# A change to a kernel

A Trainium2 kernel in raw Bass. Each change is traced through the code before it is run; then its result is given, and at the end why.

## The inputs

From the reference program:

~~~python
kernel_name = 'mk_early_fusion_d2_tok_img256_r4_e532ba'
~~~

The reference program's inputs, by name, type and shape:

~~~text
x: float32 [4, 64, 128, 64]
txt: float32 [4, 77, 64]
L0_tok_W: float32 [64, 1152]
L0_attn_Wq: float32 [64, 64]
L0_attn_bq: float32 [64]
L0_attn_Wk: float32 [64, 64]
L0_attn_bk: float32 [64]
L0_attn_Wv: float32 [64, 64]
L0_attn_bv: float32 [64]
L0_attn_Wg: float32 [64, 192]
L0_attn_bg: float32 [192]
L0_attn_input_bias: float32 [64]
L0_attn_norm_scale: float32 [64]
L0_ffn_Wr: float32 [64, 8]
L0_ffn_br: float32 [8]
L0_ffn_W1: float32 [8, 64, 64]
L0_ffn_b1: float32 [8, 64]
L0_ffn_g1: float32 [8, 64]
L0_ffn_be1: float32 [8, 64]
L0_ffn_m1: float32 [8, 64]
L0_ffn_v1: float32 [8, 64]
L0_ffn_W2: float32 [8, 64, 64]
L0_ffn_b2: float32 [8, 64]
L0_ffn_g2: float32 [8, 64]
L0_ffn_be2: float32 [8, 64]
L0_ffn_m2: float32 [8, 64]
L0_ffn_v2: float32 [8, 64]
L0_ffn_Wo: float32 [8, 64, 64]
L0_ffn_bo: float32 [8, 64]
L1_attn_W_in: float32 [256, 64]
L1_attn_conv_w: float32 [128, 4]
L1_attn_conv_b: float32 [128]
L1_attn_W_xproj: float32 [80, 128]
L1_attn_W_dt: float32 [128, 16]
L1_attn_b_dt: float32 [128]
L1_attn_A_log: float32 [128, 32]
L1_attn_D: float32 [128]
L1_attn_W_out: float32 [64, 128]
L1_attn_W_ff1: float32 [32, 64]
L1_attn_b_ff1: float32 [32]
L1_attn_W_ff2: float32 [64, 32]
L1_attn_b_ff2: float32 [64]
L1_ffn_attention_mask: float32 [8, 1, 1, 1024]
L1_ffn_wr: float32 [64, 1]
L1_ffn_br: float32 [1]
L1_ffn_w1: float32 [64, 256]
L1_ffn_b1: float32 [256]
L1_ffn_w2: float32 [256, 64]
L1_ffn_b2: float32 [64]
~~~

## The kernel

This version passes the check below. Parts that the changes do not touch are left out, as marked.

~~~python
import math
from contextlib import ExitStack
import numpy as np
import concourse.bass as bass
from concourse import mybir
F32 = mybir.dt.float32
BF16 = mybir.dt.bfloat16
ALU = mybir.AluOpType
ACT = mybir.ActivationFunctionType
AX_X = mybir.AxisListType.X
B, C, T, V = 4, 64, 128, 64
D = 64
PATCH, STRIDE, PAD = 16, 8, 8
NP_ = (T + PAD - PATCH) // STRIDE + 1
NF = PATCH // 2 + 1
assert PATCH == 2 * STRIDE and T == NP_ * STRIDE
RH = STRIDE // 2
TXT = 77
TOK = V * NP_
S = TOK + TXT
NPAIR = B // 2
L = 16
NC = -(-S // L)
SP = NC * L
NG = 3
G = SP // NG
CG = NC // NG
HC = 64 // L
E = 8
DI, DS, DTR, KC = 128, 32, 16, 4
NSEG = B * NG
NRING = 4
DB = 32
NQ = DB // (128 // DS)
NSTEP = DI // (128 // DS) // 2
NJ = DI // DB
HM = 32
HF = 256
KEEP = max(1, int(0.5 * S)) - 1
NT = -(-S // 128)
LAST = S - 128 * (NT - 1)
LASTP = SP - 128 * (NT - 1)
RMS_SCALE = 2.0 ** -30
EDGE = 2.0 ** -7
SQS = 3.0 ** -0.5
assert G <= 512 and NC % NG == 0 and SP == NG * G
OG = 7
NOG = -(-D // OG)
WEIGHTS = [("Wq", 128), ("Wk", 128), ("Wv", 128), ("Wi", 128), ("Wf", 128), ("Wo", 128), ("Wr", E), ("ebias", 128),
           ("Win", 2 * DI), ("XB", 128), ("XC", 128), ("XD", 128), ("WdtT", DI), ("WoutT", 2 * 128), ("FF1", 128),
           ("FF2", 128), ("wr", 2 * 128), ("w1", 2 * HF), ("w2", 2 * D), ("ident", 128), ("ones", 128),
           ("cmask", HC), ("hmask", 2), ("eyes", DS), ("eyes8", E), ("after", 128), ("order", NT), ("b2row", D), ("brow", E), ("A_log", DS),
           ("cwrow", KC * DI), ("ysel", NQ * DB), ("cols", 17)]
EXPERTS = [("E1", E * 128), ("E2", E * 128), ("E3", E * 128)]
COLS = ["bq", "bk", "bv", "bi", "bf", "bo", "ib", "ns", "br", "conv_b", "b_dt", "Dm", "ff1b", "ff2b", "b1a", "b1b", "b_dt_low"]
BN = ["b1", "b2", "g1", "g2", "be1", "be2", "m1", "m2", "v1", "v2"]
def places(sizes):
    at, out = 0, {}
    for name, n in sizes:
        out[name] = (at, n)
        at += n
    return out, at
def build(nc, x, txt, wdft, wts, wexp, bn, out, dbg=None):
    lay, nw = places(WEIGHTS)
    elay, ne = places(EXPERTS)
    with ExitStack() as ctx:
        def sb(name, shape, dt=F32):
            return ctx.enter_context(nc.sbuf_tensor(name, shape, dt))
        sems = {}
        def s(name):
            if name not in sems:
                sems[name] = ctx.enter_context(nc.semaphore(name))
            return sems[name]
        PS = ctx.enter_context(nc.psum_tensor("PS", [128, 8, 512], F32))
        W_ = sb("weights", [128, nw])
        def w(name):
            a, n = lay[name]
            return W_[:, a:a + n]
        def col(name):
            a = lay["cols"][0] + COLS.index(name)
            return W_[:, a:a + 1]
        H = sb("hidden", [128, NPAIR, SP])
        pool_ = sb("pair_arrays", [128, 10, NPAIR, SP])
# ... lines 84 to 100 left out
        dram_decay = nc.dram_tensor("decay_rows", [NPAIR, 2, D * NC], F32, kind="Internal").ap()
# ... lines 102 to 108 left out
        WV = [P4, P8]
        ve, dfw, hr = P1, P5, P6
        DBC = big[:, 0:NPAIR * D * NC].rearrange("p (a n) -> p a n", a=NPAIR)
        UM = big[:, NPAIR * D * NC:].rearrange("p (a n) -> p a n", a=NPAIR)
# ... lines 113 to 120 left out
        INTER_BANKS = (4, 5, 0, 1, 2, 3)
        CB = 512 // (2 * L)
        IB = -(-(NC - 1) // CB)
        NL = NPAIR * L
        EW = big[:, 0:ne]
        def ew(name, e):
            a = elay[name][0] + e * 128
            return EW[:, a:a + 128]
        def twin(a, i):
            return a.rearrange("p a t -> p (a t)")[:, i * NPAIR * G:(i + 1) * NPAIR * G].rearrange("p (a t) -> p a t", a=NPAIR)
# ... lines 131 to 136 left out
                   for i in range(2)]
        wTb = P5[:, 1, 0:SP // 2].bitcast(BF16)
        wT = P5[:, 0, :]
        pick8 = big[:, ne:ne + E * 64].bitcast(BF16)
        tstart = [min(128 * j, SP - 128) for j in range(NT)]
        def batch_array(i, b):
            return big[:, (4 * i + b) * SP:(4 * i + b + 1) * SP]
        assert 16 * SP <= 2 * NPAIR * D * NC
        B4, C4 = (pool_[:, a:a + 2].rearrange("p s a t -> p (s a t)") for a in (1, 3))
        def b4(seg):
            return B4[:, (seg % B) * SP + (seg // B) * G:(seg % B) * SP + (seg // B + 1) * G]
        def c4(seg):
            return C4[:, (seg % B) * SP + (seg // B) * G:(seg % B) * SP + (seg // B + 1) * G]
        pick = Wt[0:3 * DB, 0:NQ * 64].bitcast(BF16)
        win_tap = Wt[:, NQ * 64:NQ * 64 + KC * DI]
        stack_own = sb("spread_rows", [128, 2, NJ * G])
        stack = [[a.rearrange("p (j t) -> p j t", j=NJ) for a in two]
                 for two in ((stack_own[:, 0], stack_own[:, 1]),
                             (P1.rearrange("p a t -> p (a t)")[:, 0:NJ * G], P10.rearrange("p a t -> p (a t)")[:, 0:NJ * G]))]
        rest = [[m.rearrange("p a t -> p (a t)")[:, (NJ + i) * G:(NJ + i + 1) * G] for i in range(2)] for m in (P1, P10)]
        moved = Wt[:, 1024:1024 + 2 * G].rearrange("p (h t) -> p h t", h=2)
        order = (0, 3, 1, 2)
        def shared(t):
            return t % 4 == 3
        def inputs_to(t):
            return t - t % 4 + order.index(t % 4) + 1
        def own_to(t):
            return t + 1 - (t + 1) // 4
        def high(a):
            return a.bitcast(BF16).rearrange("p (t two) -> p t two", two=2)[:, :, 1]
        diagD = sb("D_diagonal", [128, 128])
        work = pool_[:, 5:9].rearrange("p s a t -> p (s a t)")
        dlo = [P10.rearrange("p a t -> p (a t)")[:, i * 2 * G:(i + 1) * 2 * G].rearrange("p (b t) -> p b t", b=2) for i in range(2)]
        def soft(i, k):
            a = (i * 2 + k % 2 if i < 2 else 2 + i) * B * G
            return work[:, a:a + B * G].rearrange("p (b t) -> p b t", b=B)
        def pair_of(i, p):
            return big[:, (4 * i + 2 * p) * SP:(4 * i + 2 * p + 2) * SP].rearrange("q (b t) -> q b t", b=2)
        def ring(i):
            n = 2 * NRING * G
            return [work[:, i * n:(i + 1) * n].rearrange("p (c h t) -> p c h t", c=NRING, h=2)[:, c] for c in range(NRING)]
        hbuf, hcbuf, bx = ring(0), ring(1), ring(2)
        carry = sb("scan_carry", [128, B * DS])
        CARRIED = (NG - 1) * B * NSTEP
        STACKED = 16 * 2 * 3 * NJ
        def at(i, seg):
            a = (4 * i + seg % B) * SP + (seg // B) * G
            return big[:, a:a + G]
        def at_k(i, k):
            return big[:, 4 * i * SP:4 * (i + 1) * SP].rearrange("p (b t) -> p b t", b=B)[:, :, k * G:(k + 1) * G]
        TOK_BANKS = ((0, 1, 2), (3, 6, 7), (4, 5, 6), (7, 0, 1))
        wrow = [(P5, P6)[b // 2][:, b % 2] for b in range(B)]
        hid = [P7, P8, P9, P10]
        RES = big[:, 0:B * NT * D].rearrange("p (b j d) -> p b j d", b=B, j=NT)
        beats = [big[:, 4096 + i * 640:4096 + i * 640 + SP // 2].bitcast(BF16) for i in range(3)]
        later = Wt[:, 0:SP]
        ROWS = [(128, [(b, 4 * i + j) for j in range(4)]) for b in range(B) for i in range(2)] + \
               [(LAST, [(b, NT - 1) for b in range(B)])]
        RANK_BANKS = (3, 6)
        RESID = [(p, j, nj, n) for p in range(NPAIR) for j, nj, n in ((0, 4, 128), (4, 4, 128), (NT - 1, 1, LAST))]
        groups = [(p, k) for p in range(NPAIR) for k in range(NG)]
        NGR = len(groups)
        def cols(k):
            return slice(k * G, (k + 1) * G)
        def half(b):
            return slice(64 * (b % 2), 64 * (b % 2) + 64)
        def block_pieces(b, h):
            b0, b1, b2 = TOK_BANKS[b]
            return [(b0, 1, 0, 7), (b1, 0, 7, 8), (b2, 0, 15, 1)] if h else [(b0, 0, 0, 8), (b1, 0, 8, 8)]
        def chunks(a):
            return a.rearrange("p (c r) -> p c r", r=L)
        def stepper(eng, name):
            n = [0]
            def step(ins):
                n[0] += 1
                ins.then_inc(s(name), 1)
                eng.wait_ge(s(name), n[0])
            return step
        def seq_of(e):
            return e * 128, min(128, SP - e * 128)
        def ln_mean(pe, n, g):
            p, k = groups[g]
            if g >= 2:
                pe.wait_ge(s("ln_centred"), NGR * (n - 1) + g - 1)
            nc.tensor.matmul(PS[:, g % 2, 0:G], w("ones"), H[:, p, cols(k)], start=True, stop=True).then_inc(s("ln_mean"), 1)
        def ln_var(pe, n, g, sq):
            p, k = groups[g]
            pe.wait_ge(s("ln_sq"), NGR * (n - 1) + g + 1)
            if g >= 2:
                pe.wait_ge(s("ln_ln"), NGR * (n - 1) + g - 1)
            nc.tensor.matmul(PS[:, 2 + g % 2, 0:G], w("ones"), sq[:, p, cols(k)], start=True, stop=True).then_inc(s("ln_var"), 1)
        def ln_square(act, n, g, xc, sq):
            p, k = groups[g]
            act.wait_ge(s("ln_centred"), NGR * (n - 1) + g + 1)
            nc.scalar.activation(sq[:, p, cols(k)], xc[:, p, cols(k)], ACT.Square).then_inc(s("ln_sq"), 1)
        def ln_log(act, n, g, rs):
            p, k = groups[g]
            act.wait_ge(s("ln_var"), NGR * (n - 1) + g + 1)
            nc.scalar.activation(rs[:, p, cols(k)], PS[:, 2 + g % 2, 0:G], ACT.Ln, bias=EPS5, scale=1.0 / D).then_inc(s("ln_ln"), 1)
        def ln_root(act, n, gs, rs):
            act.wait_ge(s("ln_ln"), NGR * (n - 1) + gs[-1] + 1)
            for g in gs:
                p, k = groups[g]
                nc.scalar.activation(rs[:, p, cols(k)], rs[:, p, cols(k)], ACT.Exp, scale=-0.5).then_inc(s("ln_rs"), 1)
        def ln_centre(dve, n, g, xc):
            p, k = groups[g]
            dve.wait_ge(s("ln_mean"), NGR * (n - 1) + g + 1)
            nc.vector.scalar_tensor_tensor(xc[:, p, cols(k)], PS[:, g % 2, 0:G], -1.0 / D, H[:, p, cols(k)],
                                           ALU.mult, ALU.add).then_inc(s("ln_centred"), 1)
        def ln_scale(dve, n, g, xc, rs):
            p, k = groups[g]
            dve.wait_ge(s("ln_rs"), NGR * (n - 1) + g + 1)
            nc.vector.tensor_tensor(xc[:, p, cols(k)], xc[:, p, cols(k)], rs[:, p, cols(k)], ALU.mult).then_inc(s("ln_out"), 1)
        def ln_pe(pe, n, ready, sq):
            for g in range(NGR + 1):
                if g < NGR:
                    ready(g)
                    ln_mean(pe, n, g)
                if g >= 1:
                    ln_var(pe, n, g - 1, sq)
        def ln_act(act, n, xc, sq, rs):
            for g in range(NGR + 1):
                if g < NGR:
                    ln_square(act, n, g, xc, sq)
                if g >= 1:
                    ln_log(act, n, g - 1, rs)
            ln_root(act, n, range(NGR), rs)
        def ln_dve(dve, n, xc, rs):
            for g in range(NGR):
                ln_centre(dve, n, g, xc)
            for g in range(NGR):
                ln_scale(dve, n, g, xc, rs)
        block = ctx.enter_context(nc.Block())
        @block.sync
        def _(sp):
# ... lines 272 to 292 left out
            sp.dma_start(EW, wexp).then_inc(s("experts_in"), 16)
            for seg in range(NSEG):
                sp.wait_ge(s("rest_ready"), seg + 1)
                if seg == 1:
# ... lines 297 to 299 left out
                if seg >= 2:
                    sp.wait_ge(s("x_spread"), NSTEP * (seg - 1))
                    sp.wait_ge(s("dt_spread"), NSTEP * (seg - 1))
                for a in range(2):
                    for part, rows in enumerate((at(1 + a, seg), rest[a][0], rest[a][1])):
# ... lines 305 to 307 left out
            for x_, (n, members) in enumerate(ROWS):
                b, j = members[0]
                sp.wait_ge(s("rows_ready"), x_ + 1)
                if n == 128:
                    sp.dma_start(out[b, 128 * j:128 * (j + 4), :].rearrange("(j p) d -> p j d", p=128),
                                 RES[:, b, j:j + 4, :]).then_inc(s("out_done"), 16)
                else:
                    sp.dma_start(out[:, 128 * j:S, :].rearrange("b p d -> p b d"), RES[0:n, :, j, :]).then_inc(s("out_done"), 16)
            sp.wait_ge(s("out_done"), 16 * len(ROWS))
        @block.tensor
        def _(pe):
# ... lines 319 to 324 left out
            def tokens_pe(b):
                pe.wait_ge(s(f"x_in{b}"), 32)
                for i, (m0, nm) in enumerate(((0, 8), (8, 8), (NP_, 1))):
                    if nm == 1:
                        pe.wait_ge(s("x_pad"), b + 1)
                    for q in range(RH):
                        last = nc.tensor.matmul(PS[:, TOK_BANKS[b][i], 0:nm * V], Wtok[:, q].rearrange("p h o -> p (h o)"),
                                                xs[:, b, m0:m0 + nm, q, :], start=(q == 0), stop=(q == RH - 1))
                last.then_inc(s("tok_ps"), 1)
# ... lines 334 to 391 left out
            def turn(u):
                p, (t0, n) = u // NT, seq_of(u % NT)
                if u >= 2:
                    pe.wait_ge(s("rows_ev"), u - 1)
                nc.tensor.transpose(PS[0:n, 6 + u % 2, 0:128], ve[:, p, t0:t0 + n], w("ident"))
                nc.tensor.transpose(PS[0:n, 6 + u % 2, 128:256], k_[:, p, t0:t0 + n], w("ident")).then_inc(s("rows_ps"), 1)
            def chunks_of(x_):
                i = x_ % IB
                return range(1 + i * CB, min(1 + (i + 1) * CB, NC))
# ... lines 401 to 433 left out
            for x_ in range(NPAIR * IB):
                for c in chunks_of(x_):
                    if x_ >= 2 or c not in early_chunks:
                        inter(x_, c)
            pe.wait_ge(s("inter_moved"), NPAIR * IB)
# ... lines 439 to 444 left out
            def ready2(g):
                pe.wait_ge(s("mlstm_out"), g + 1)
# ... lines 447 to 460 left out
            NX = NG * E
            def layer1(n):
                if n >= 1:
                    pe.wait_ge(s("h1_ev"), n)
                for p in range(NPAIR):
                    last = nc.tensor.matmul(PS[:, 2 + p, 0:G], ew("E1", n % E), P1[:, p, cols(n // E)],
                                            start=True, stop=True)
                last.then_inc(s("l1_ps"), 1)
            def layer2(n):
                pe.wait_ge(s("h1_ev"), n + 1)
                if n >= 1:
                    pe.wait_ge(s("h2_ev"), n)
                for p in range(NPAIR):
                    last = nc.tensor.matmul(PS[:, 4 + p, 0:G], ew("E2", n % E), twin(h1b, n % 2)[:, p, :],
                                            start=True, stop=True)
                last.then_inc(s("l2_ps"), 1)
            def spread_weight(n):
                if n >= 2:
                    pe.wait_ge(s("hw_ready"), n - 1)
                nc.tensor.matmul(PS[:, 6 + n % 2, 0:G], pick8[:, (n % E) * 128:(n % E + 1) * 128], wTb[:, cols(n // E)],
                                 start=True, stop=True).then_inc(s("spread_w"), 1)
            def layer3(n):
                k, e = n // E, n % E
                pe.wait_ge(s("hw_ready"), n + 1)
                if e == 0 and k >= 1:
                    pe.wait_ge(s("ffn_out"), k)
                for p in range(NPAIR):
                    last = nc.tensor.matmul(PS[:, p, 0:G], ew("E3", e), twin(hwb, n % 2)[:, p, :],
                                            start=(e == 0), stop=False)
                    if e == E - 1:
                        pe.wait_ge(s("bias_weights"), 1)
                        last = nc.tensor.matmul(PS[:, p, 0:G], w("ebias"), wT[:, cols(k)], start=False, stop=True)
                last.then_inc(s("l3_ps"), 1)
# ... lines 494 to 503 left out
            def ready3(g):
                pe.wait_ge(s("ffn_out"), g % NG + 1)
                if g == 0:
                    pe.wait_ge(s("ffn_out"), NG)
            ln_pe(pe, 3, ready3, P2)
            pe.wait_ge(s("win_ready"), 1)
            def in_proj(u):
# ... lines 511 to 517 left out
                for j in reversed(range(KC)):
                    back = KC - 1 - j
                    skip = back if k == 0 else 0
                    for b2 in range(2):
                        last = nc.tensor.matmul(PS[:, bank + b2, skip:G], win_tap[64 * b2:64 * b2 + 64, j * DI:(j + 1) * DI],
# ... lines 523 to 529 left out
            def u_of(u, b2):
                return batch_array(0, 2 * (u % NPAIR) + b2)[:, cols(u // NPAIR)]
# ... lines 532 to 545 left out
            def steps_of(u):
                bank = 4 * (u % 2)
                pe.wait_ge(s("dlo_ev"), u + 1)
                for b2 in range(2):
                    last = nc.tensor.matmul(PS[:, bank + b2, 0:G], w("WdtT"), dlo[u % 2][:, b2, :], start=True, stop=True)
                last.then_inc(s("dt_ps"), 1)
                pe.wait_ge(s("b_ev"), u + 1)
                for b2 in range(2):
                    last = nc.tensor.matmul(PS[:, bank + 2 + b2, 0:G], w("XC"), u_of(u, b2), start=True, stop=True)
                last.then_inc(s("c_ps"), 1)
            for u in range(NPAIR * NG):
                in_proj(u)
            for u in range(NPAIR * NG):
                low_rank(u)
                if u:
                    steps_of(u - 1)
            steps_of(NPAIR * NG - 1)
            pe.wait_ge(s("pick_ready"), 1)
            pe.wait_ge(s("dt_abs"), NPAIR * NG)
            pe.wait_ge(s("dt_relu"), NPAIR * NG)
            pe.wait_ge(s("c_ev"), NPAIR * NG)
            pe.wait_ge(s("diag_ready"), 1)
            def spread_input(t):
                seg, i = t // NSTEP, t % NSTEP
                if i == 0 and t % 4 == 0:
                    pe.wait_ge(s(f"stack_in{seg % 2}"), STACKED * (seg // 2 + 1))
                if t % 4 == 0 and t:
                    pe.wait_ge(s("b_used"), own_to(t - 2))
                elif t % 4 == 3:
                    pe.wait_ge(s("b_used"), own_to(t - 3))
                elif t % 4 == 1:
                    pe.wait_ge(s("x_moved"), t // 4 + 1)
                elif t:
                    pe.wait_ge(s("b_used"), own_to(t - 1))
                for h in range(2):
                    last = nc.tensor.matmul(PS[:, 2 + h, 0:G], pick[:, (i // 2) * 128:(i // 2 + 1) * 128],
                                            high(stack[seg % 2][1][0:3 * DB, 2 * (i % 2) + h]), start=True, stop=True)
                last.then_inc(s("x_spread"), 1)
            def spread_step(t):
                seg, i = t // NSTEP, t % NSTEP
                if t >= 2:
                    pe.wait_ge(s("scanned"), 2 * (t - 1))
                for h in range(2):
                    last = nc.tensor.matmul(PS[:, 4 + 2 * (t % 2) + h, 0:G], pick[:, (i // 2) * 128:(i // 2 + 1) * 128],
                                            high(stack[seg % 2][0][0:3 * DB, 2 * (i % 2) + h]), start=True, stop=True)
                last.then_inc(s("dt_spread"), 1)
            def start_y(seg):
                if seg >= 2:
                    pe.wait_ge(s("ys_ready"), seg - 1)
                nc.tensor.matmul(PS[:, seg % 2, 0:G], diagD[:, :], at(0, seg), start=True, stop=False,
                                 skip_group_check=True)
            def add_y(t):
                seg, i = t // NSTEP, t % NSTEP
                if i == 0:
                    start_y(seg)
                pe.wait_ge(s("hc_ready"), t + 1)
                for h in range(2):
                    r = DB * (2 * (i % 2) + h)
                    last = nc.tensor.matmul(PS[r:r + DB, seg % 2, 0:G], w("ysel")[:, (i // 2) * DB:(i // 2 + 1) * DB],
                                            hcbuf[t % NRING][:, h, :], start=False, stop=(i == NSTEP - 1 and h == 1),
                                            skip_group_check=True)
                last.then_inc(s("y_added"), 1)
            for t in range(NSEG * NSTEP):
                if t % 4 == 1:
                    spread_input(t + 2)
                    spread_step(t)
                    spread_input(t)
                else:
                    if not shared(t):
                        spread_input(t)
                    spread_step(t)
                if t % 2 == 0 and t >= 4:
                    add_y(t - 4)
                    add_y(t - 3)
            for t in range(NSEG * NSTEP - 4, NSEG * NSTEP):
                add_y(t)
            pe.wait_ge(s("ys_ready"), NSEG)
            for g in range(NGR + 2):
                if g < NGR:
                    p, k = groups[g]
                    if g >= 2:
                        pe.wait_ge(s("mo_ev"), g - 1)
                    for b2 in range(2):
                        last = nc.tensor.matmul(PS[:, g % 2, 0:G], w("WoutT")[:, b2 * 128:(b2 + 1) * 128],
                                                batch_array(3, 2 * p + b2)[:, cols(k)], start=(b2 == 0), stop=(b2 == 1))
                    last.then_inc(s("mo_ps"), 1)
                if 1 <= g <= NGR:
                    p, k = groups[g - 1]
                    pe.wait_ge(s("mo_ev"), g)
                    if g >= 3:
                        pe.wait_ge(s("ff1_ev"), g - 2)
                    nc.tensor.matmul(PS[:, 2 + (g - 1) % 2, 0:G], w("FF1"), P1[:, p, cols(k)],
# ... lines 638 to 645 left out
            def ready4(g):
                pe.wait_ge(s("mamba_out"), g + 1)
            ln_pe(pe, 4, ready4, P2)
            pe.wait_ge(s("ln_out"), 4 * NGR)
            def weight_rows(b):
                for k in range(NG):
                    m = b * NG + k
                    if m >= 2:
                        pe.wait_ge(s("wrow_ev"), m - 1)
                    nc.tensor.matmul(PS[:, m % 2, 0:G], w("wr")[:, (b % 2) * 128:(b % 2 + 1) * 128], P1[:, b // 2, cols(k)],
                                     start=True, stop=True).then_inc(s("wrow_ps"), 1)
            def weight_columns(b):
                pe.wait_ge(s("wrow_ev"), NG * (b + 1))
                if b:
                    pe.wait_ge(s("wcol_ev"), b)
                for j in range(NT):
                    t0, n = j * 128, (128 if j < NT - 1 else LAST)
                    last = nc.tensor.transpose(PS[0:n, 2, b * NT + j:b * NT + j + 1], wrow[b][0:1, t0:t0 + n],
                                               w("ident")[0:1, 0:1])
                last.then_inc(s("wcol_ps"), 1)
# ... lines 666 to 670 left out
            def fill(b):
                steps = [[] for _ in range(NT)]
                for y in range(2 * NG):
                    steps[y].append((hidden, (b, y)))
                if b == 0:
                    for i in range(len(RESID)):
                        steps[i + 1].append((residual_rows, (i,)))
                else:
                    steps[1].append((rows_out, (2 * (b - 1),)))
                    steps[4].append((rows_out, (2 * (b - 1) + 1,)))
                return steps
            def hidden(b, y):
                m = b * 2 * NG + y
                if m >= 2:
                    pe.wait_ge(s("hid_ready"), m - 1)
                nc.tensor.matmul(PS[:, 4 + m % 2, 0:G], w("w1")[:, (b % 2) * HF + (y // NG) * 128:(b % 2) * HF + (y // NG + 1) * 128],
                                 P1[:, b // 2, cols(y % NG)], start=True, stop=True).then_inc(s("hid_ps"), 1)
            def residual_rows(i):
                pr, j0, nj, n = RESID[i]
                pe.wait_ge(s("residual"), 1)
                pe.wait_ge(s("wrow_ev"), B * NG)
                if i >= 2:
                    pe.wait_ge(s("resid_ev"), i - 1)
                for j in range(nj):
                    last = nc.tensor.transpose(PS[0:n, i % 2, j * 128:(j + 1) * 128],
                                               P4[:, pr, (j0 + j) * 128:(j0 + j) * 128 + n], w("ident"))
                last.then_inc(s("resid_ps"), 1)
# ... lines 698 to 711 left out
            for b in range(B):
# ... lines 713 to 715 left out
                for j in range(NT):
                    x_ = b * NT + j
                    n = 128 if j < NT - 1 else LAST
                    pe.wait_ge(s("beats_ready"), x_ + 1)
                    for i in range(j, NT):
                        ni = 128 if i < NT - 1 else LAST
                        last = nc.tensor.matmul(PS[0:ni, RANK_BANKS[b % 2], i:i + 1], beats[x_ % 3][0:n, 128 * i:128 * i + ni],
                                                one_bf[0:n, :], start=(j == 0 and i == 0), stop=(j == i), skip_group_check=True)
                    last.then_inc(s("rank_ps"), 1)
                    for work, args in steps[j]:
# ... lines 726 to 729 left out
        def _(act):
            step = stepper(act, "act_step")
            def f(o, i, fn, **kw):
                return nc.scalar.activation(o, i, fn, **kw)
            def exp_ln_tables():
                nc.scalar.preload_act_table_set("natural_log_exp_and_others")
            exp_ln_tables()
            act.wait_ge(s("const_ready"), 1)
            def pad(b):
                act.wait_ge(s(f"x_in{b}"), 32)
                for hh in range(2):
                    ins = f(xs[half(hh), b, NP_], xs[64:128, b, NP_ - 1, RH - 1:RH, :].to_broadcast([64, RH, V]), ACT.Copy)
                ins.then_inc(s("x_pad"), 1)
            def shift_block(b):
                act.wait_ge(s("tok_ps"), b + 1)
                for bank, m, n, nm in block_pieces(b, 1 - b % 2):
                    ins = f(shifted[half(b), b // 2, n * V:(n + nm) * V], PS[half(1 - b), bank, m * V:(m + nm) * V], ACT.Copy)
                ins.then_inc(s("tok_shift"), 1)
# ... lines 748 to 851 left out
            def hidden1(n):
                act.wait_ge(s("l1_ps"), n + 1)
                if n >= 2:
                    act.wait_ge(s("l2_ps"), n - 1)
                e = n % E
                f(twin(h1b, n % 2), PS[:, 2:4, 0:G], ACT.Relu, bias=bnb[:, 0, e:e + 1],
                  scale=bns[:, 0, e:e + 1]).then_inc(s("h1_ev"), 1)
            def hidden2(n):
                act.wait_ge(s("l2_ps"), n + 1)
                if n >= 2:
                    act.wait_ge(s("hw_ready"), n - 1)
                e = n % E
                f(twin(h2b, n % 2), PS[:, 4:6, 0:G], ACT.Relu, bias=bnb[:, 1, e:e + 1],
                  scale=bns[:, 1, e:e + 1]).then_inc(s("h2_ev"), 1)
# ... lines 866 to 872 left out
            def pair_cols(i, u):
                return pair_of(i, u % NPAIR)[:, :, cols(u // NPAIR)]
# ... lines 875 to 880 left out
            def left(u):
                bank = 4 * (u % 2)
                act.wait_ge(s("dlo_ps"), u + 1)
                if u >= 2:
                    act.wait_ge(s("dt_ps"), u - 1)
                f(dlo[u % 2], PS[:, bank:bank + 2, 0:G], ACT.Copy).then_inc(s("dlo_ev"), 1)
                act.wait_ge(s("b_ps"), u + 1)
                p, k = u % NPAIR, u // NPAIR
                f(B4[:, 2 * p * SP:2 * (p + 1) * SP].rearrange("q (b t) -> q b t", b=2)[:, :, cols(k)],
                  PS[:, bank + 2:bank + 4, 0:G], ACT.Copy).then_inc(s("b_ev"), 1)
            def magnitude(u):
                bank, p, k = 4 * (u % 2), u % NPAIR, u // NPAIR
                act.wait_ge(s("dt_ps"), u + 1)
                if k >= 2:
                    act.wait_ge(s("dt_series"), k - 1)
                f(soft(0, k)[:, 2 * p:2 * p + 2, :], PS[:, bank:bank + 2, 0:G], ACT.Abs, bias=col("b_dt")).then_inc(s("dt_abs"), 1)
            def logarithms(k):
                act.wait_ge(s("dt_abs"), NPAIR * (k + 1))
                f(soft(0, k), soft(0, k), ACT.Exp, scale=-1.0).then_inc(s("dt_exp"), 1)
                act.wait_ge(s("dt_exp"), k + 1)
                if k:
                    act.wait_ge(s("dt_sum"), k)
                f(soft(2, k), soft(0, k), ACT.Ln, bias=ONE).then_inc(s("dt_log"), 1)
            def square(k):
                act.wait_ge(s("dt_low"), k + 1)
                act.wait_ge(s("dt_log"), k + 1)
                f(soft(0, k), soft(3, k), ACT.Square, bias=SQB, scale=SQS).then_inc(s("dt_square"), 1)
# ... lines 908 to 911 left out
                    magnitude(u - 1)
                    if u % 2 == 0:
                        logarithms(u // 2 - 1)
                        square(u // 2 - 1)
            def decay(t):
                seg, i = t // NSTEP, t % NSTEP
                act.wait_ge(s("dt_spread"), t + 1)
                for h in range(2):
                    g = (2 * (i % 2) + h) * NQ + i // 2
                    bank = 4 + 2 * (t % 2) + h
                    f(PS[:, bank, 0:G], PS[:, bank, 0:G], ACT.Exp, scale=aneg[:, g:g + 1]).then_inc(s("decay"), 1)
            act.wait_ge(s("a_ready"), 1)
            def move_input(t):
                act.wait_ge(s("x_spread"), inputs_to(t))
                if t >= 4:
                    act.wait_ge(s("bx_ready"), t // 4)
                f(moved, PS[:, 2:4, 0:G], ACT.Copy).then_inc(s("x_moved"), 1)
            def carry_on(t):
                b, i = t // NSTEP % B, t % NSTEP
                act.wait_ge(s("scanned"), 2 * (t + 1))
                f(carry[:, b * DS + 2 * i:b * DS + 2 * i + 2], hbuf[t % NRING][:, :, G - 1], ACT.Copy).then_inc(s("carried"), 1)
            for t in range(NSEG * NSTEP):
                decay(t)
                if t % 4 == 0:
                    move_input(t + 3)
                if 1 <= t <= CARRIED:
                    carry_on(t - 1)
            for g in range(NGR + 2):
                if g < NGR:
                    p, k = groups[g]
                    act.wait_ge(s("mo_ps"), g + 1)
                    f(P1[:, p, cols(k)], PS[:, g % 2, 0:G], ACT.Copy).then_inc(s("mo_ev"), 1)
                if g >= 2:
                    p, k = groups[g - 2]
                    act.wait_ge(s("ff2_ps"), g - 1)
                    f(P4[:, p, cols(k)], PS[:, 4 + g % 2, 0:G], ACT.Sigmoid, bias=col("ff2b")).then_inc(s("ff2_ev"), 1)
            exp_ln_tables()
            ln_act(act, 4, P1, P2, P3)
            def weight_columns(b):
                act.wait_ge(s("wcol_ps"), b + 1)
                f(wcol[:, b, 0:NT - 1], PS[:, 2, b * NT:b * NT + NT - 1], ACT.Copy)
                f(wcol[0:LAST, b, NT - 1:NT], PS[0:LAST, 2, b * NT + NT - 1:b * NT + NT], ACT.Copy).then_inc(s("wcol_ev"), 1)
            for b in range(B):
                for k in range(NG):
                    m = b * NG + k
                    act.wait_ge(s("wrow_ps"), m + 1)
# ... lines 958 to 961 left out
            def residual_part(i):
                pr, j0, nj, n = RESID[i]
                act.wait_ge(s("resid_ps"), i + 1)
                f(RES[0:n, 2 * pr:2 * pr + 2, j0:j0 + nj, :].rearrange("q b j d -> q j b d"),
                  PS[0:n, i % 2, 0:nj * 128].rearrange("q (j b d) -> q j b d", j=nj, b=2), ACT.Copy).then_inc(s("resid_ev"), 1)
            for b in range(B):
                for y in range(2 * NG):
                    m = b * 2 * NG + y
                    act.wait_ge(s("hid_ps"), m + 1)
                    f(hid[b][:, y // NG, cols(y % NG)], PS[:, 4 + m % 2, 0:G], ACT.Gelu_apprx_tanh,
                      bias=col("b1a" if y < NG else "b1b")).then_inc(s("hid_ready"), 1)
                    if b == 0 and y:
                        residual_part(y - 1)
                if b == 0:
                    residual_part(len(RESID) - 1)
        @block.gpsimd
        def _(pool):
            step = stepper(pool, "pool_step")
            def forward_decays():
                pool.wait_ge(s("ik_ready"), 1)
                pool.wait_ge(s("iv_ready"), 1)
                pool.wait_ge(s("lag_prod"), NL // 2 + 1)
                fc, dc = (a.rearrange("p a (c r) -> p a c r", r=L) for a in (fs, dfw))
                step(nc.gpsimd.tensor_copy(dc[:, :, :, 0], fc[:, :, :, 0]))
                for r in range(1, L):
                    step(nc.gpsimd.tensor_tensor(dc[:, :, :, r], dc[:, :, :, r - 1], fc[:, :, :, r], ALU.mult))
                step(nc.gpsimd.tensor_copy(dend[:, :, :], dc[:, :, :, L - 1]))
                nc.gpsimd.memset(dend[:, :, 0:1], 0.0).then_inc(s("dend_ready"), 1)
                pool.wait_ge(s("dend_ready"), 1)
            pool.wait_ge(s("qkv_ev"), 3 * NGR)
            pool.wait_ge(s("tok_ps"), 4)
            for n in range(NL):
                lag, p = n // NPAIR, n % NPAIR
                if n >= 4:
                    pool.wait_ge(s("lag_ps"), n - 3)
                nc.gpsimd.tensor_tensor(prod[n % 4][:, 0:NC * (L - lag)].rearrange("p (c r) -> p c r", r=L - lag),
                                        chunks(q_[:, p, :])[:, :, lag:L], chunks(k_[:, p, :])[:, :, 0:L - lag],
                                        ALU.mult).then_inc(s("lag_prod"), 1)
                if n == 3:
                    pool.wait_ge(s("factors"), 2)
                    nc.gpsimd.tensor_tensor(v_, v_, li, ALU.mult).then_inc(s("iv_ready"), 1)
                if n == NL // 2:
                    forward_decays()
            pool.wait_ge(s("lag_read"), NL)
            pool.wait_ge(s("lag_ve"), NL)
            for p in range(NPAIR):
                step(nc.gpsimd.memset((P8, P10)[p], 0.0))
                for b2 in range(2):
                    ins = nc.gpsimd.tensor_copy(qdiag[p][half(b2), :, b2], chunks(q_[half(b2), p, :]))
                ins.then_inc(s("qdiag_ready"), 1)
                pool.wait_ge(s("qdiag_ready"), p + 1)
            pool.wait_ge(s("states"), NPAIR)
            nc.gpsimd.tensor_copy(pick8.rearrange("p (e m) -> p e m", e=E),
                                  w("eyes8").unsqueeze(2).to_broadcast([128, E, 128])).then_inc(s("experts_zero"), 1)
            pool.wait_ge(s("gated"), NPAIR)
            pool.wait_ge(s("experts_zero"), 1)
            nc.gpsimd.memset(P5, 0.0).then_inc(s("experts_zero"), 1)
            pool.wait_ge(s("u_mm"), 4 * NT)
            pool.wait_ge(s("experts_zero"), 2)
            nc.gpsimd.tensor_copy(pick.rearrange("p (e m) -> p e m", e=DB),
                                  w("eyes")[0:3 * DB].unsqueeze(2).to_broadcast([3 * DB, DB, DS])).then_inc(s("pick_ready"), 1)
            nc.gpsimd.tensor_tensor(win_tap.rearrange("p (j e) -> p j e", j=KC), w("cwrow").rearrange("p (j e) -> p j e", j=KC),
                                    w("Win")[:, 0:DI].unsqueeze(1).to_broadcast([128, KC, DI]), ALU.mult).then_inc(s("win_ready"), 1)
            pool.wait_ge(s("gateT"), 2)
            nc.gpsimd.tensor_copy(wT[0:32], wTb[0:32]).then_inc(s("bias_weights"), 1)
            def output_term(t):
                seg, i = t // NSTEP, t % NSTEP
                pool.wait_ge(s("scanned"), 2 * (t + 1))
                if t >= NRING:
                    pool.wait_ge(s("y_added"), t - NRING + 1)
                nc.gpsimd.tensor_tensor(hcbuf[t % NRING], hbuf[t % NRING], c4(seg).unsqueeze(1).to_broadcast([128, 2, G]),
                                        ALU.mult).then_inc(s("hc_ready"), 1)
            def input_term(t):
                pool.wait_ge(s("x_moved"), t // 4 + 1)
                if t >= NRING:
                    pool.wait_ge(s("scanned"), 2 * (t - NRING + 1))
                nc.gpsimd.tensor_tensor(bx[t % NRING], b4(t // NSTEP).unsqueeze(1).to_broadcast([128, 2, G]), moved,
                                        ALU.mult).then_inc(s("bx_ready"), 1)
            for t in range(NSEG * NSTEP):
                if t % 4 == 0:
                    input_term(t + 3)
                output_term(t)
            pool.wait_ge(s("x_spread"), NSTEP * NSEG)
            pool.wait_ge(s("dt_spread"), NSTEP * NSEG)
            nc.gpsimd.memset(later[:, 128:SP], 1.0)
            nc.gpsimd.tensor_copy(later[:, 0:128], w("after")).then_inc(s("later_ready"), 1)
            pool.wait_ge(s("ln_out"), 4 * NGR)
            nc.gpsimd.tensor_tensor(P4, H[:, :, :], P1, ALU.add).then_inc(s("residual"), 1)
        @block.vector
        def _(dve):
            step = stepper(dve, "dve_step")
            tt = nc.vector.tensor_tensor
            stt = nc.vector.scalar_tensor_tensor
            ts = nc.vector.tensor_scalar
            for c_, v in zip((EPS5, EPS8, ONE, HALF_LN, LN_EDGE, SQB),
                             (1e-5, 1e-8 * RMS_SCALE, 1.0, 0.5 * math.log(RMS_SCALE), -math.log1p(EDGE), -0.75 * SQS)):
                nc.vector.memset(c_, v)
            nc.vector.memset(one_bf[:, :], 1.0)
            nc.vector.memset(EPS3, 1e-3).then_inc(s("const_ready"), 1)
            nc.vector.memset(H[:, :, S:SP], 0.0).then_inc(s("txt_ev"), 1)
# ... lines 1062 to 1069 left out
            def tokens_dve(b):
                dve.wait_ge(s("tok_shift"), b + 1)
                Hp = H[half(b), b // 2, 0:TOK].rearrange("q (v n) -> q n v", n=NP_)
                for bank, m, n, nm in block_pieces(b, b % 2):
                    ins = tt(Hp[:, n:n + nm], PS[half(b), bank, m * V:(m + nm) * V].rearrange("q (n v) -> q n v", v=V),
                             shifted[half(b), b // 2, n * V:(n + nm) * V].rearrange("q (n v) -> q n v", v=V), ALU.add)
                ins.then_inc(s("tokens"), 1)
# ... lines 1077 to 1083 left out
            def qkv(p):
                dve.wait_ge(s("ln_out"), (p + 1) * NG)
                dve.wait_ge(s("ln_var"), (p + 1) * NG)
                for r, (dst, bias, scale) in enumerate(((q_, "bq", 1.0), (k_, "bk", float(D) ** -0.5), (v_, "bv", 1.0))):
                    for k in range(NG):
                        m = (p * 3 + r) * NG + k
                        dve.wait_ge(s("qkv_ps"), m + 1)
                        ts(dst[:, p, cols(k)], PS[:, 6 + m % 2, 0:G], col(bias), scale, ALU.add, ALU.mult).then_inc(s("qkv_ev"), 1)
# ... lines 1092 to 1149 left out
            def state_scan(p):
                dve.wait_ge(s("decay_in"), 64)
                dve.wait_ge(s("u_ev"), 2 * NT * (p + 1))
                nc.vector.tensor_tensor_scan(UM[:, p, :], DBC[:, p, :], UM[:, p, :], 0.0, ALU.mult,
                                             ALU.add).then_inc(s("states"), 1)
# ... lines 1155 to 1217 left out
            for n in range(NG * E + 1):
                if n < NG * E:
# ... lines 1220 to 1223 left out
                    tt(twin(hwb, n % 2), twin(h2b, n % 2), PS[:, 6 + n % 2:7 + n % 2, 0:G].to_broadcast([128, NPAIR, G]),
                       ALU.mult).then_inc(s("hw_ready"), 1)
                if n and n % E == 0:
                    k = n // E - 1
                    dve.wait_ge(s("l3_ps"), n)
# ... lines 1229 to 1234 left out
            def evacuate(u):
                bank, p, k = 4 * (u % 2), u % NPAIR, u // NPAIR
                dve.wait_ge(s("dt_ps"), u + 1)
                dve.wait_ge(s("dt_abs"), u + 1)
                if k >= 2:
                    dve.wait_ge(s("dt_large"), k - 1)
                ts(soft(1, k)[:, 2 * p:2 * p + 2, :], PS[:, bank:bank + 2, 0:G], col("b_dt_low"), -math.log1p(EDGE),
                   ALU.add, ALU.max).then_inc(s("dt_relu"), 1)
                dve.wait_ge(s("c_ps"), u + 1)
                nc.vector.tensor_copy(C4[:, 2 * p * SP:2 * (p + 1) * SP].rearrange("q (b t) -> q b t", b=2)[:, :, cols(k)],
                                      PS[:, bank + 2:bank + 4, 0:G]).then_inc(s("c_ev"), 1)
            def softplus(k):
# ... lines 1247 to 1257 left out
                dve.wait_ge(s("dt_sum"), k + 1)
                tt(at_k(2, k), dt, at_k(0, k), ALU.mult).then_inc(s("dt_ready"), 1)
            step(ts(col("b_dt_low"), col("b_dt"), -math.log1p(EDGE), None, ALU.add))
            def split(seg):
                if seg % B == 0:
                    dve.wait_ge(s("dt_ready"), seg // B + 1)
                if seg:
                    dve.wait_ge(s(f"stack_in{(seg - 1) % 2}"), STACKED * ((seg - 1) // 2 + 1))
                else:
                    dve.wait_ge(s("xc_ps"), NPAIR * NG)
                    dve.wait_ge(s("z_ps"), NPAIR * NG)
# ... lines 1269 to 1274 left out
            for u in range(NPAIR * NG):
                evacuate(u)
                if u % 2:
                    softplus(u // 2)
                    if u == 1:
                        split(0)
            dve.wait_ge(s("dt_ready"), NG)
            dve.wait_ge(s("b_ev"), NPAIR * NG)
            def input_term(t):
                seg = t // NSTEP
                dve.wait_ge(s("x_spread"), inputs_to(t))
                tt(bx[t % NRING], b4(seg).unsqueeze(1).to_broadcast([128, 2, G]), PS[:, 2:4, 0:G], ALU.mult).then_inc(s("b_used"), 1)
            def scan_half(t, h):
                seg, i = t // NSTEP, t % NSTEP
                b, k = seg % B, seg // B
                if h == 0:
                    if shared(t):
                        dve.wait_ge(s("bx_ready"), t // 4 + 1)
                    else:
                        dve.wait_ge(s("b_used"), own_to(t))
                    if t >= NRING:
                        dve.wait_ge(s("hc_ready"), t - NRING + 1)
# ... lines 1297 to 1299 left out
                nc.vector.tensor_tensor_scan(hbuf[t % NRING][:, h, :], PS[:, 4 + 2 * (t % 2) + h, 0:G], bx[t % NRING][:, h, :],
                                             carry[:, a:a + 1] if k else 0.0, ALU.mult, ALU.add).then_inc(s("scanned"), 1)
            def finish_y(seg):
                dve.wait_ge(s("y_added"), NSTEP * (seg + 1))
                tt(at(3, seg), at(3, seg), PS[:, seg % 2, 0:G], ALU.mult).then_inc(s("ys_ready"), 1)
            for t in range(NSEG * NSTEP):
                if t:
                    scan_half(t - 1, 0)
                if not shared(t):
                    input_term(t)
                if t:
                    scan_half(t - 1, 1)
                if t % NSTEP == 2 and t // NSTEP < NSEG - 1:
                    split(t // NSTEP + 1)
                if t % NSTEP == 6 and t >= NSTEP:
                    finish_y(t // NSTEP - 1)
            for h in range(2):
                scan_half(NSEG * NSTEP - 1, h)
            finish_y(NSEG - 1)
            for g in range(NGR + 2):
                if 1 <= g <= NGR:
# ... lines 1321 to 1339 left out
            def select(b):
                dve.wait_ge(s("rank_ps"), NT * (b + 1))
                dve.wait_ge(s("beats_ready"), NT * (b + 1))
                for a, n in ((slice(0, NT - 1), 128), (slice(NT - 1, NT), LAST)):
                    sv = sel3[0:n, b, a]
                    step(tt(sv, PS[0:n, RANK_BANKS[b % 2], a], lost3[0:n, b, a], ALU.subtract))
                    step(tt(sv, sv, w("order")[0:n, a], ALU.is_lt))
                    last = tt(sv, sv, wcol[0:n, b, a], ALU.mult)
                    if n == 128:
                        step(last)
                last.then_inc(s("sel_ready"), 1)
            def rows_of(x_):
                n, members = ROWS[x_]
                b, j = members[0]
                if n == 128:
                    weight, rows = sel3[:, b, j:j + 4], RES[:, b, j:j + 4, :]
                else:
                    weight, rows = sel3[0:n, :, NT - 1], RES[0:n, :, NT - 1, :]
                y = ytmp[0:n, x_ % 2]
# ... lines 1359 to 1365 left out
            for b in range(B):
                dve.wait_ge(s("wcol_ev"), b + 1)
                dve.wait_ge(s("wrow_ev"), NG * (b + 1))
                for j in range(NT):
                    t0, n = j * 128, (128 if j < NT - 1 else LAST)
                    x_ = b * NT + j
                    if x_ >= 3:
                        dve.wait_ge(s("rank_ps"), x_ - 2)
                    stt(beats[x_ % 3][0:n, t0:S], wrow[b][0:n, t0:S], wcol[0:n, b, j:j + 1], later[0:n, 0:S - t0], ALU.is_le,
                        ALU.mult, accum_out=lost[0:n, x_:x_ + 1]).then_inc(s("beats_ready"), 1)
                    if b and j == 1:
                        select(b - 1)
                    if b and j == 4:
                        rows_of(2 * (b - 1))
                    if b and j == 7:
                        rows_of(2 * (b - 1) + 1)
            select(B - 1)
            for x_ in range(2 * (B - 1), len(ROWS)):
                rows_of(x_)
def pack(inputs):
    f = {k: np.asarray(v) for k, v in inputs.items()}
    z = np.float32
    def diag2(a):
        o = np.zeros((2 * a.shape[0], 2 * a.shape[1]), z)
        o[:a.shape[0], :a.shape[1]] = a
        o[a.shape[0]:, a.shape[1]:] = a
        return o
    def twice(a):
        return np.concatenate([a, a], 0)
    def rows(a):
        o = np.zeros((128, a.shape[1]), z)
        o[:a.shape[0]] = a
        return o
    def wide(a):
        return np.ascontiguousarray(rows(a.T).T)
    def column(v):
        return rows(v.reshape(-1, 1))
# ... lines 1403 to 1412 left out
    parts = {
        "Wq": diag2(f["L0_attn_Wq"]), "Wk": diag2(f["L0_attn_Wk"]), "Wv": diag2(f["L0_attn_Wv"]),
        "Wi": diag2(wg[:, 0:D]), "Wf": diag2(wg[:, D:2 * D]), "Wo": diag2(wg[:, 2 * D:]),
        "Wr": twice(f["L0_ffn_Wr"]), "ebias": rows(np.tile(f["L0_ffn_bo"], (3, 2))),
# ... lines 1417 to 1425 left out
        "after": (idx[None] > idx[:, None]).astype(z),
        "order": (KEEP - (S - 1 - (idx[:, None] + 128 * np.arange(NT)[None]))).astype(z),
        "b2row": np.tile(f["L1_ffn_b2"], (128, 1)), "brow": np.tile(f["L0_ffn_br"], (128, 1)),
        "A_log": f["L1_attn_A_log"].reshape(DI // 4, 4, DS).transpose(1, 2, 0).reshape(128, DI // 4),
        "cwrow": np.tile(f["L1_attn_conv_w"].T.reshape(1, KC * DI), (128, 1)),
        "ysel": (4 * np.arange(NQ)[None, :, None] + (idx // DS)[:, None, None] == np.arange(DB)[None, None, :]).astype(z).reshape(128, NQ * DB),
    }
    two = {"bq": f["L0_attn_bq"], "bk": f["L0_attn_bk"], "bv": f["L0_attn_bv"], "bi": bg[0:D], "bf": bg[D:2 * D],
           "bo": bg[2 * D:], "ib": f["L0_attn_input_bias"], "ns": f["L0_attn_norm_scale"],
           "ff1b": f["L1_attn_b_ff1"], "ff2b": f["L1_attn_b_ff2"], "br": np.tile(f["L1_ffn_br"], 64)}
    one = {"conv_b": f["L1_attn_conv_b"], "b_dt": f["L1_attn_b_dt"], "b_dt_low": f["L1_attn_b_dt"], "Dm": f["L1_attn_D"],
           "b1a": f["L1_ffn_b1"][0:128], "b1b": f["L1_ffn_b1"][128:]}
    parts["cols"] = np.concatenate([column(np.concatenate([two[n]] * 2) if n in two else one[n]) for n in COLS], 1)
    wts = np.concatenate([parts[n] for n, _ in WEIGHTS], 1)
    wexp = np.concatenate([diag2(f[f"L0_ffn_{n}"][e]) for n in ("W1", "W2", "Wo") for e in range(E)], 1)
# ... lines 1441 to 1451 left out
def kernel(**inputs):
    import concourse.bacc as bacc
    from concourse.bass_utils import run_bass_kernel_spmd
    nc = bacc.Bacc("TRN2", target_bir_lowering=False, num_devices=1)
    arrays = {k: np.ascontiguousarray(v) for k, v in pack(inputs).items()}
    args = {k: nc.dram_tensor(f"in_{k}", a.shape, mybir.dt.from_np(a.dtype), kind="ExternalInput").ap()
            for k, a in arrays.items()}
    out = nc.dram_tensor("out_h", (B, S, D), F32, kind="ExternalOutput").ap()
    build(nc, out=out, **args)
    r = run_bass_kernel_spmd(nc, [{f"in_{k}": a for k, a in arrays.items()}], core_ids=[0])
    return r.results[0]["out_h"]
~~~

## The check

Each version is built for the chip and then run in the instruction-level simulator with its race detector on. The run must end, and the outputs must be finite and agree with the reference within bounds. A version can fail by a data race, a semaphore race, a deadlock, NaN or inf, wrong values, a read of memory that it has not written, or a refusal by the build. The simulator fills memory that was never written with NaN and refuses most reads of bytes that still belong to an earlier tile. The race detector takes semaphore waits and drains, with what follows from them, as order. Queue order serves between TensorE's matmuls and transposes, except in the row-tile case below; on another engine it does not order a compute instruction's write after an earlier compute instruction's read, whatever the distance. It also counts as data races, when nothing orders them, two engines on one PSUM bank and 32-partition quadrant, reads included; two matmuls from different row tiles of one tiling mode into one bank and quadrant; and two Pool instructions in which different Q7 cores both read or both write the same 16 partitions, the cores being counted from each operand's start partition. A wait on an engine's compute instruction covers its earlier compute instructions. Most reads of SBUF or PSUM bytes last written under another tensor's name are refused, padding included.

## Change 1, to the kernel above

~~~diff
--- before.py
+++ after.py
@@ -155,7 +155,7 @@
                              (P1.rearrange("p a t -> p (a t)")[:, 0:NJ * G], P10.rearrange("p a t -> p (a t)")[:, 0:NJ * G]))]
         rest = [[m.rearrange("p a t -> p (a t)")[:, (NJ + i) * G:(NJ + i + 1) * G] for i in range(2)] for m in (P1, P10)]
         moved = Wt[:, 1024:1024 + 2 * G].rearrange("p (h t) -> p h t", h=2)
-        order = (0, 3, 1, 2)
+        order = (3, 0, 1, 2)
         def shared(t):
             return t % 4 == 3
         def inputs_to(t):
@@ -567,16 +567,14 @@
             pe.wait_ge(s("diag_ready"), 1)
             def spread_input(t):
                 seg, i = t // NSTEP, t % NSTEP
-                if i == 0 and t % 4 == 0:
+                if i == 3:
                     pe.wait_ge(s(f"stack_in{seg % 2}"), STACKED * (seg // 2 + 1))
-                if t % 4 == 0 and t:
-                    pe.wait_ge(s("b_used"), own_to(t - 2))
-                elif t % 4 == 3:
-                    pe.wait_ge(s("b_used"), own_to(t - 3))
-                elif t % 4 == 1:
+                if t % 4 == 0:
                     pe.wait_ge(s("x_moved"), t // 4 + 1)
-                elif t:
+                elif t % 4 < 3:
                     pe.wait_ge(s("b_used"), own_to(t - 1))
+                elif t > 3:
+                    pe.wait_ge(s("b_used"), own_to(t - 5))
                 for h in range(2):
                     last = nc.tensor.matmul(PS[:, 2 + h, 0:G], pick[:, (i // 2) * 128:(i // 2 + 1) * 128],
                                             high(stack[seg % 2][1][0:3 * DB, 2 * (i % 2) + h]), start=True, stop=True)
@@ -605,15 +603,13 @@
                                             hcbuf[t % NRING][:, h, :], start=False, stop=(i == NSTEP - 1 and h == 1),
                                             skip_group_check=True)
                 last.then_inc(s("y_added"), 1)
+            spread_input(3)
             for t in range(NSEG * NSTEP):
-                if t % 4 == 1:
-                    spread_input(t + 2)
-                    spread_step(t)
+                if not shared(t):
                     spread_input(t)
-                else:
-                    if not shared(t):
-                        spread_input(t)
-                    spread_step(t)
+                elif t + 4 < NSEG * NSTEP:
+                    spread_input(t + 4)
+                spread_step(t)
                 if t % 2 == 0 and t >= 4:
                     add_y(t - 4)
                     add_y(t - 3)
@@ -930,10 +926,11 @@
                 b, i = t // NSTEP % B, t % NSTEP
                 act.wait_ge(s("scanned"), 2 * (t + 1))
                 f(carry[:, b * DS + 2 * i:b * DS + 2 * i + 2], hbuf[t % NRING][:, :, G - 1], ACT.Copy).then_inc(s("carried"), 1)
+            move_input(3)
             for t in range(NSEG * NSTEP):
+                if shared(t) and t + 4 < NSEG * NSTEP:
+                    move_input(t + 4)
                 decay(t)
-                if t % 4 == 0:
-                    move_input(t + 3)
                 if 1 <= t <= CARRIED:
                     carry_on(t - 1)
             for g in range(NGR + 2):
~~~

### Trace

1. Hunks in order.
 - `order` becomes `(3, 0, 1, 2)`. It feeds `inputs_to`, so it changes the `x_spread` values awaited by ACT and DVE.
 - `spread_input` has new waits on `stack_in`, `x_moved` and `b_used`, guarding PSUM banks 2 and 3 and the `stack` tiles.
 - The PE loop gets `spread_input(3)` in front, then `spread_input(t + 4)` at each shared step.
 - The ACT loop gets `move_input(3)` in front and `move_input(t + 4)` before `decay(t)` at shared t. It touches `moved`, and through `x_moved` the Pool's `bx[3]`.

2. Constants: NP_=16, TOK=1024, S=1101, NC=69, SP=1104, G=368, NSTEP=16, NSEG=12, so 192 steps. The new PE input order is 3,0,1,2,7,4,5,6,11 and so on. `inputs_to(3)`=1, `inputs_to(0)`=2, `inputs_to(1)`=3, `inputs_to(2)`=4, `inputs_to(7)`=5, `inputs_to(4)`=6. These match the issue positions. The last shared input is 191, issued at t=187; t=191 is excluded by `t + 4 < NSEG * NSTEP`. `x_spread` therefore reaches 192, which the Pool's later wait needs, and 48 moves are issued.

3. Is any input overwritten in banks 2 and 3 before its reader is done? Input 0 waits `x_moved` ≥ 1, the move of input 3. Input 1 waits `own_to(0)`=1 and input 2 waits `own_to(1)`=2. Input 7 waits `own_to(2)`=3, the read of input 2. Input 4 waits `x_moved` ≥ 2. Input 11 waits `own_to(6)`=6, the sixth own read, that of input 6. Input 191 waits `own_to(186)`=187-46=141, and the own steps through 186 number 141. Input 3 is first; ahead of it stand the waits on `dt_abs`, `dt_relu` and `c_ev`, and `b_ev` in `steps_of`. The ACT and DVE reads of the two banks alternate with a PE write between them, so no collision arises.

4. Does the stack wait come early enough? The first input of segment s is now i=3, issued at t=16s-1, and `if i == 3:` waits for that segment's DMA. `spread_step(16s)` follows on the same queue. The DMA into a reused stack waits for `NSTEP * (seg - 1)` of both spreads. Because each four inputs form a closed block, count 16m still means inputs 0 to 16m-1. Lines 297 to 299, for seg 1, are left out. The printed waits close the rest.

5. Can the queues lock? First trip: PE input 3 gives `x_spread` 1, ACT moves, `x_moved`=1, the Pool makes `bx[3]`, PE input 0 proceeds and step 0 lets `decay(0)` run. At t=3 PE input 7 needs `b_used` 3. DVE gives that at its t=2, after `scan_half(1, 0)`, whose decay preceded. ACT `move_input(7)` needs `x_spread` 5 and `bx_ready` 1, both available. PE step 3 needs `scanned` 4, scans 0 and 1. At t=7 `move_input(11)` needs `bx_ready` 2, hence Pool `input_term(7)`, hence scan 3, which DVE issues in its t=4 around input 4; input 4 needs only `x_moved` 2. At t=187 the same pattern holds with `x_spread` 189 and `bx_ready` 47. `carry_on` needs scans whose decays are earlier on ACT. No cycle is seen in printed lines.

6. Ring reuse: DVE `input_term(t)` overwrites a slot read by scan t-4. PE input t for an own t follows `spread_step(t - 1)`, which waited `scanned` ≥ 2(t-2), through scan t-3. The Pool's slot 3 waits `2 * (t - NRING + 1)` for t ≥ 4. `moved` waits `bx_ready` ≥ t//4. These close; only the first fill of `bx[3]`, which has no `scanned` wait, remains.

7. What did those bytes hold before? `work` is 8832 columns. `ring(2)` starts at 2×2944=5888, so `bx[3]` is columns 8096 to 8832. `soft(3, k)` starts at 5×1472=7360 and ends at 8832. The first Pool write to `bx[3]` therefore lands on the last two batches of `soft(3, k)`, which k=2 used last. Who orders the softplus work before that write?

8. The Pool's `input_term(3)` waits only `x_moved` ≥ 1. ACT's `move_input(3)` waits `x_spread` ≥ 1, and PE's input 3 waits `stack_in0`, `dt_abs`, `dt_relu`, `c_ev`, `pick_ready` and `diag_ready`. On DVE, `c_ev` 6 comes from `evacuate(5)`, and `softplus(2)` is issued after it. So `c_ev` does not cover `softplus(2)`. `stack_in0` follows `split(0)`, at u=1, earlier still. ACT queue order puts `square(2)` ahead of the move, so its read of `soft(3, 2)` and the DVE write counted by `dt_low` are covered.

9. Does DVE use `soft(3, 2)` after `square(2)`? The body of `softplus` is partly left out. The printed parts show `Square` with scale 3^-0.5 and bias -0.75·3^-0.5, giving x²/3 - x/2 + 3/16 into `soft(0)`. A log1p series x(1 - x/2 + x²/3) must then be multiplied by x again, and x is the `soft(3)` operand of the square. The semaphore `dt_series`, which releases `soft(0)`, fits that product. It would be a DVE read of `soft(3, 2)` after `dt_square`.

10. In the former order input 3 came second and waited `b_used` ≥ `own_to(0)`=1. That increment follows `dve.wait_ge(s("dt_ready"), NG)` on DVE, so all of `softplus(2)` was ordered before the Pool write. The new `elif t > 3:` leaves input 3 without any `b_used` wait. `magnitude` waits `dt_series` only up to 1, and no printed Pool wait names a softplus semaphore. The setters of `diag_ready` and `a_ready` are not printed, though nothing printed ties them to the end of `softplus(2)`. DVE and Pool are independent engines, as the Trainium skill's architecture page states; only a semaphore orders them.

11. Other first writes: `moved` sits at `Wt[:, 1024:1760]`, apart from `pick` and `win_tap`, which end at 1024. `hbuf` and `hcbuf` also overlay soft tiles, but their writes follow the DVE wait on `dt_ready`, directly or through `scanned`. DVE's own `bx` slots also come after that wait.

12. Weighing: banks, counts, stack reuse and progress close. The first `bx[3]` fill has lost its order against the tail of DVE's `softplus(2)` on the same columns. The detector would report it whatever the timing. Residual doubt lies in the unprinted softplus lines and the `diag_ready` setter. The forecast is a data race in SBUF between the Pool and DVE.

Verdict before the run: it fails with a data race (chance of passing: 12 in 100).

### Result

The version failed with a data race.

~~~text
RaceCondition: Single-core race (core 0)
WRITE(pair_arrays) without proper synchronization with prior op READ(pair_arrays) which is DVE instruction #343, but this WRITE is only synchronized with DVE instructions through #341.
Prior Instruction I-7524 : DVE TensorScalarPtr wait:S[dt_square]>=3 out=[dt.float32@big_set+5152:[[17664, 128], [1104, 4], [1, 368]]] in=[dt.float32@pair_arrays_set+11040:[[22080, 128], [1, 1472]], 0.8125, dt.float32@pair_arrays_set+18400:[[22080, 128], [1, 1472]]] op0=AluOpType.add reverse0=False op1=AluOpType.mult reverse1=False apply_transpose=False is_tensor_scalar_addr=False is_scalar_tensor_tensor=True is_tensor_tensor_scan=False negate_second_output=False  update:S[dt_series]++1
Current Instruction I-5996 :  PL TensorTensor wait:S[x_moved]>=1 out=[dt.float32@pair_arrays_set+19136:[[22080, 128], [1, 736]]] in=[dt.float32@pair_arrays_set+2208:[[22080, 128], [0, 2], [1, 368]], dt.float32@token_weights_set+1024:[[2048, 128], [1, 736]]] op=AluOpType.mult  update:S[bx_ready]++1
~~~

## Trying a fix

Step 10 found it. The prior read is DVE #343, the `dt_series` product of `softplus(2)`, reading 1472 columns from 18400; the Pool write of `bx[3]` starts at 19136, inside them, with only `x_moved` >= 1 awaited and DVE covered through #341.

~~~diff
--- before.py
+++ after.py
@@ -1035,4 +1035,5 @@
                 nc.gpsimd.tensor_tensor(bx[t % NRING], b4(t // NSTEP).unsqueeze(1).to_broadcast([128, 2, G]), moved,
                                         ALU.mult).then_inc(s("bx_ready"), 1)
+            pool.wait_ge(s("dt_ready"), NG)
             for t in range(NSEG * NSTEP):
                 if t % 4 == 0:
~~~

The third `dt_ready` increment ends `softplus(2)` on DVE, so the Pool wait covers #343 and every earlier DVE use of `soft(3, 2)`. Nothing printed before that increment needs this Pool loop, so no cycle appears, and 3 is the final count. The early input and move on PE and ACT stay. The remaining risk is that `moved` is now filled before `dt_ready`, should an unprinted line use its bytes; steps 3 to 6 hold for the rest. Chance of passing: 88 in 100.

The patched version passed the check.

The pass confirms that Pool's wait closes the race and that the bytes of `moved` cause no report; the patched version was not run on a chip. It cures the fault. `dt_ready` is counted later than `dt_series`, so it may order slightly more than the reported read needs. It gives up starting the first `bx[3]` fill before `softplus(2)` ends; PE's input 3 and ACT's move stay early. The same wait before `spread_input(3)` on PE is another place, not run.

## Why change 1 failed

The deciding rule, that independent engines are ordered only by semaphores, is the Trainium skill's architecture page's. Before the change, DVE's own wait on `dt_ready` stood ahead of its first `b_used` increment, and PE's input 3 waited for that increment, so the order reached Pool through `x_spread` and `x_moved`. A chip could compute wrong step sizes here; not run there.

The trace in hindsight. Steps 7 to 10 decided it: the overlap of `bx[3]` with `soft(3, k)`, the missing order behind `softplus(2)`, and the lost `b_used` wait.

Step 9 rested on the left-out body of `softplus`, inferring a DVE read of `soft(3, 2)` after the square. The message confirms it: I-7524 waits `dt_square`, adds 0.8125 = 1 - 3/16, multiplies by `soft(3, 2)` and increments `dt_series`. Step 10's doubt about `diag_ready` and `a_ready` is settled too: neither supplies the order, since the write is ordered only through DVE #341. The patched version keeps the new input order, so in the simulator steps 3 to 6, on banks, stacks and progress, hold as well.

To carry over. When a reordering moves a ring's first fill earlier, find which former user of those bytes the removed wait had ordered indirectly, through every engine in the chain, and check that some remaining wait covers that user's last access, read or write.
